# RWKV time mixing and sparse FFN, then SSD with gated FFN

A Trainium2 kernel in raw Bass, and a series of changes to it. Each change is traced through the code, then its result is given.

The kernel carries eight tiles of 256 tokens through two layers: time mixing with a sparse FFN (tile `a`), and an SSD layer with a gated FFN (tile `b`, one tile behind). The first round works on `a` alone, the loop on both, the last round on `b` alone, and each engine runs its own instruction list for each kind of round. PSUM is eight banks whose named fills follow a fixed list: for the n-th fill of a bank `open_bank` waits for `freed` >= n and `wait_freed` for n + 1, so each fill opens only when the one before it has been freed. Counting semaphores such as `lev_ready`, `lev_done`, `var_ready` and `sparse_ready` order the engines, and `did`/`after` order dependent steps within an engine. SP loads weights and tokens, and each load group has its own semaphore.

## The inputs

The reference program's inputs, by name, type and shape:

~~~text
L0_attn_x: float32 [2, 1024, 256]
L0_attn_time_maa_x: float32 [1, 1, 256]
L0_attn_time_maa_w: float32 [1, 1, 256]
L0_attn_time_maa_k: float32 [1, 1, 256]
L0_attn_time_maa_v: float32 [1, 1, 256]
L0_attn_time_maa_r: float32 [1, 1, 256]
L0_attn_time_maa_g: float32 [1, 1, 256]
L0_attn_time_maa_w1: float32 [256, 160]
L0_attn_time_maa_w2: float32 [5, 32, 256]
L0_attn_time_decay: float32 [1, 1, 256]
L0_attn_time_decay_w1: float32 [256, 64]
L0_attn_time_decay_w2: float32 [64, 256]
L0_attn_time_faaaa: float32 [4, 64]
L0_attn_W_r: float32 [256, 256]
L0_attn_W_k: float32 [256, 256]
L0_attn_W_v: float32 [256, 256]
L0_attn_W_g: float32 [256, 256]
L0_attn_W_o: float32 [256, 256]
L0_attn_ln_gamma: float32 [256]
L0_attn_ln_beta: float32 [256]
L0_ffn_w_gate: float32 [256, 1024]
L0_ffn_w_up: float32 [256, 1024]
L0_ffn_w_down: float32 [1024, 256]
L1_attn_w_in: float32 [1024, 256]
L1_attn_w_param: float32 [1032, 256]
L1_attn_w_out: float32 [256, 512]
L1_ffn_w_gate: float32 [1024, 256]
L1_ffn_w_up: float32 [1024, 256]
L1_ffn_w_down: float32 [256, 1024]
~~~

## The kernel

This version passes the check below. Parts that the changes do not touch are left out, as marked.

~~~python
from contextlib import ExitStack
import concourse.bass as bass
from concourse import mybir
F32 = mybir.dt.float32
BF16 = mybir.dt.bfloat16
I8 = mybir.dt.int8
ALU = mybir.AluOpType
ACT = mybir.ActivationFunctionType
AX = mybir.AxisListType
P = 128
TOKENS, BATCH, C = 2048, 2, 256
T = 256
NT = TOKENS // T
NQ = T // P
CH = C // P
HEADS, HD = 4, 64
DMIX, NMIX, DDEC = 32, 5, 64
HID = 1024
SH, SD = 8, 64
SEQ_T = 128
SCH = SEQ_T * SH // P
CHT = P // SH
LN_EPS = 1e-5
GN_EPS = 1e-5 * 8.0 ** 2
DECAY_CAP = 110.0
NEG = -1.0e30
LEVELS = [1, 2, 4, 8, 16, 32, 64]
BLOCKS = {s: sum(CH * T // z for z in (1, 2, 4, 8, 16, 32, 64) if z < s) for s in (1, 2, 4, 8, 16, 32, 64, 128)}
VEC = {n: i for i, n in enumerate(["maa_x", "maa_w", "maa_k", "maa_v", "maa_r", "maa_g", "decay", "bonus", "gamma", "beta"])}
FEAT = {"w": 0, "k": 1, "v": 2, "r": 3, "g": 4}
FILLS = [["xT", "mix_w", "dw", "k", "L0", "k0T", "p3g", "F0"],
         ["p0g", "mix_k", "p1g", "mix_g", "L1", "kv", "p3u", "yT"],
         ["p0u", "mix_r", "p1u", "r", "g", "p2g", "Y0", "s0"],
         ["a", "mix_v", "w", "v", "p2u", "Y1"],
         ["xT1", "csum", "C1", "bt0", "sc1", "ys1", "n1u", "n3u"],
         ["dt", "B0", "res0", "bt1", "sc3", "n0g", "n2g", "s1"],
         ["X0", "B1", "res1", "sc0", "st", "n0u", "n2u", "F1"],
         ["X1", "C0", "csT", "sc2", "ys0", "n1g", "n3g"]]
BANKS = len(FILLS)
RING = BANKS // 2
BANK = {n: b for b, names in enumerate(FILLS) for n in names}
NTH = {n: i + 1 for names in FILLS for i, n in enumerate(names)}
PER = [len(names) for names in FILLS]
LAST_FILLS = ["xT1", "dt", "X0", "X1", "csum", "B0", "B1", "C0", "C1", "n0g", "n0u", "n1g", "n1u", "res0", "res1",
              "csT", "bt0", "bt1", "sc0", "sc2", "sc1", "sc3", "n2g", "n2u", "st", "n3g", "n3u", "ys0", "ys1", "F1",
              "s1"]
FIRST_FILLS = [["xT", "mix_w", "dw", "k", "L0", "k0T"],
               ["mix_k", "L1", "kv", "yT"],
               ["mix_r", "r", "Y0", "s0"],
               ["a", "mix_v", "v", "Y1"],
               ["p0g", "p2g", "g"], ["p0u", "w", "p2u", "F0"], ["p1g", "mix_g", "p3g"], ["p1u", "p3u"]]
FIRST = {n: (b, i + 1) for b, names in enumerate(FIRST_FILLS) for i, n in enumerate(names)}
EXTRA = [len(names) - (PER[b] if b < RING else 0) for b, names in enumerate(FIRST_FILLS)]
FILLED_BEFORE = [EXTRA[b] + (NT * PER[b] + (b == BANK["xT"]) if b < RING else (NT - 1) * PER[b]) for b in range(BANKS)]
class Tile:
    def __init__(self, reg, off=0, first=False, last=False):
        self.reg, self.off, self.first, self.last = reg, off, first, last
    def count(self, per, n):
        return n + per * self.off if self.reg is None else self.reg * per + (n + per * self.off)
    def place(self, name):
        if self.last:
            i = LAST_FILLS.index(name)
            return i % BANKS, FILLED_BEFORE[i % BANKS] + i // BANKS + 1
        if self.first:
            return FIRST[name]
        b = BANK[name]
        return b, self.count(PER[b], NTH[name] + EXTRA[b])
    def at(self):
        return self.off if self.reg is None else self.reg + self.off
    def next(self):
        return Tile(self.reg, self.off + 1)
def build_block(nc, A):
    with ExitStack() as ctx:
        def sb(name, shape, dt=F32):
            return ctx.enter_context(nc.sbuf_tensor(name, shape, dt))
        def sem(name):
            return ctx.enter_context(nc.semaphore(name))
        W = {n: sb("sb_" + n, list(A[n].shape)) for n in A
# ... lines 79 to 89 left out
        X = sb("X", [P, NQ, C])
# ... lines 91 to 105 left out
        S = sb("S", [P, NQ + 1, CH, P])
# ... lines 107 to 124 left out
        BC = sb("BC", [P, 2, SEQ_T, SH])
# ... lines 126 to 143 left out
        psum = ctx.enter_context(nc.psum_tensor("psum", [P, BANKS, 512], F32))
        def ps(t, name):
            return psum[:, t.place(name)[0], :]
# ... lines 147 to 203 left out
        class Steps:
            def __init__(self, eng, s):
                self.eng, self.s, self.n = eng, s, 0
            def did(self, ins):
                self.n += 1
                ins.then_inc(self.s, 1)
                return self.n
            def after(self, n=None):
                if self.n:
                    self.eng.wait_ge(self.s, self.n if n is None else n)
            def restart(self):
                self.after()
# ... lines 216 to 220 left out
        def wait_freed(eng, t, name):
            b, n = t.place(name)
            eng.wait_ge(freed[b], n + 1)
# ... lines 224 to 229 left out
        cs_dram, x_dram = A["cs_dram"], A["x_dram"]
        def rounds(eng, one):
            one(Tile(None, 0, first=True), None)
            with eng.Fori(1, NT) as it:
# ... lines 234 to 236 left out
        def _(sp_):
            def load(names, group):
                for n in names:
                    dst = W[n] if n in ("w_mix2b", "w_dec2") else W[n][:, :]
                    sp_.dma_start(dst, A[n]).then_inc(loads[group], 16)
            def ffn_units(first, end, group):
                for n in ("f_gate", "f_up"):
                    sp_.dma_start(W[n].rearrange("p (h c) -> p h c", h=CH)[:, :, first:end],
                                  A[n].rearrange("p (h c) -> p h c", h=CH)[:, :, first:end]).then_inc(loads[group], 16)
            def tokens(name, first):
                return A[name][bass.ds(first, T), :].rearrange("(q p) c -> p q c", p=P)
            def wait(s, value):
                sp_.wait_ge(s, value)
                sp_.sem_inc(passed, 1)
            def one(a, b, last=False):
                if a:
                    wait(xn_ready, a.count(1, 1))
# ... lines 254 to 276 left out
                                  x_dram.rearrange("(c p d) -> p c d", p=P, d=SD)).then_inc(X_rows, 16)
                    wait(out_ready, b.count(1, 2))
                    sp_.dma_start(tokens("out", b.at() * T), thFB[:, :].rearrange("p (q c) -> p q c", q=NQ)).then_inc(
                        out_stored, 16)
            for s in (X_rows, X_stored, cs_stored, cs_loaded, out_stored):
                sp_.sem_inc(s, 16)
            for s in (x1_saved, out_ready):
                sp_.sem_inc(s, 1)
            sp_.dma_start(X[:, :, :], tokens("x", 0)).then_inc(x_loaded, 16)
            load(["vecs"], "vecs")
            ffn_units(0, 2 * P, "ffn0")
            load(["w_mix1", "w_mix2a", "w_mix2b"], "mix")
            load(["w_dec1", "w_dec2", "w_rkvgo"], "proj")
            ffn_units(2 * P, HID, "ffn0_rest")
            load(["f_down"], "down0")
            one(Tile(None, 0, first=True), None)
            load(["w_dt", "w_X", "w_B", "w_C", "w_res", "w_sout"], "ssd")
            load(["n_gate", "n_up", "n_down"], "ffn1")
            with sp_.Fori(1, NT - 1) as it:
                one(Tile(it), Tile(it, -1))
            one(Tile(None, NT - 1), Tile(None, NT - 2), last=True)
            one(None, Tile(None, NT - 1, last=True))
            sp_.wait_ge(out_stored, 16 * (NT + 1))
        @block.gpsimd
        def _(pool):
            steps = Steps(pool, pool_step)
            def did(ins):
                steps.did(ins)
                steps.after()
            g = nc.gpsimd
            did(g.memset(ident[:, :], 0.0))
            did(g.affine_select(out=ident[:, :], in_=ident[:, :], compare_op=ALU.not_equal, fill=1.0, base=0,
                                pattern=[[-1, P]], channel_multiplier=1))
            did(g.memset(half_neg[:, :], -0.5))
# ... lines 311 to 340 left out
            steps.restart()
            def one(a, b):
                if b:
                    pool.wait_ge(cs_loaded, b.count(64, 80))
                    pool.sem_inc(passed, 1)
                    g.affine_select(out=cs_row[:, :, :], in_=cs_row[:, :, :], compare_op=ALU.is_ge, fill=NEG, base=0,
                                    pattern=[[0, NQ * SCH], [1, P]], channel_multiplier=-1).then_inc(cs_masked, 1)
                if a:
                    rsqrt(a.count(3, 2))
                if b:
                    pool.wait_ge(cs_half_exp, b.count(1, 1))
                    wait_freed(pool, b, "C1")
                    g.tensor_tensor(cs_half[:, :], cs_half[:, :], BC[:, 1, :, :].rearrange("p t h -> p (t h)"),
                                    ALU.mult).then_inc(Cdec_ready, 1)
                if a:
                    rsqrt(a.count(3, 3), head_rstd, head_var, NQ * HEADS)
                    rsqrt(a.count(3, 4))
                steps.restart()
            rounds(pool, one)
        @block.scalar
        def _(act):
            steps = Steps(act, act_step)
            a_ = nc.scalar
            def ffn_tanh(t, name, buf, ready, made=None):
                wait_filled(act, t, name + "g")
                if made:
                    wait_freed(act, t, made + "u")
                a_.activation(buf[:, :], ps(t, name + "g")[:, :], ACT.Tanh, scale=0.5).then_inc(ready, 1)
            def ffn_abs(t, n):
                wait_freed(act, t, f"p{n}u")
                if n >= 2:
                    act.wait_ge(beats_ready, t.count(1, 1))
                i = 2 * (n % 2)
                a_.activation(habs[:, i:i + 2, :], hid[:, 2 * n:2 * n + 2, :], ACT.Abs).then_inc(abs_ready, 1)
            def copy(t, dst, name, parts):
                wait_filled(act, t, name)
                free(a_.activation(dst, ps(t, name)[:, :].rearrange("p (h t) -> p h t", h=parts), ACT.Identity), t, name)
# ... lines 378 to 390 left out
            def xnT_copy(t):
                wait_filled(act, t, "xT")
                free(a_.activation(xnT[:, :, 1:T + 1], ps(t, "xT")[:, :].rearrange("p (h t) -> p h t", h=CH),
                                   ACT.Identity), t, "xT")
            def one(a, b):
# ... lines 396 to 419 left out
                def decay_tanh():
                    wait_filled(act, a, "dw")
                    free(a_.activation(decT, ps(a, "dw")[DDEC:P, 0:T], ACT.Tanh), a, "dw")
                def decay_exp():
# ... lines 424 to 427 left out
                    free(ins, a, "w")
                def block_decays():
                    act.wait_ge(sums_ready, a.count(1, 1))
                    a_.activation(dec[:, :], dec[:, :], ACT.Exp, scale=-1.0).then_inc(dec_ready, 1)
                def receptances():
                    wait_filled(act, a, "r")
                    a_.activation(flat(rT), ps(a, "r")[:, :], ACT.Identity)
                    for h in range(CH):
                        u0 = 2 * VEC["bonus"] + h
                        ins = a_.activation(rU[:, h, :], ps(a, "r")[:, h * T:(h + 1) * T], ACT.Identity,
                                            scale=vec[:, u0:u0 + 1])
                    free(ins, a, "r")
                def gate_tanh():
                    wait_filled(act, a, "g")
                    a_.activation(flat(gT), ps(a, "g")[:, :], ACT.Tanh, scale=0.5).then_inc(g_tanh, 1)
# ... lines 443 to 448 left out
                def others():
                    wait_filled(act, a, "L0")
                    wait_filled(act, a, "L1")
                    for e in range(2):
                        free(a_.activation(other[:, e, :, :].rearrange("p g x -> p (g x)"), lev_pair[0:64, e, 0:CH * NQ * 64],
                                           ACT.Identity), a, f"L{e}")
# ... lines 455 to 457 left out
                def squares():
                    act.wait_ge(yc_ready, a.count(1, 1))
                    a_.activation(flat(ysq), flat(yc), ACT.Square).then_inc(ysq_ready, 1)
                def ffn_tanh_0():
                    wait_filled(act, a, "F0")
                    a_.activation(thF[:, :], ps(a, "F0")[:, :], ACT.Tanh, scale=0.25).then_inc(thF_ready, 1)
                def out_scaled():
                    wait_filled(act, a, "yT")
                    for h in range(CH):
                        g0, b0 = 2 * VEC["gamma"] + h, 2 * VEC["beta"] + h
                        ins = a_.activation(ynT[:, h, :], ps(a, "yT")[:, h * T:(h + 1) * T], ACT.Identity,
                                            scale=vec[:, g0:g0 + 1], bias=vec[:, b0:b0 + 1])
                    free(ins, a, "yT")
                def next_copied():
                    act.wait_ge(carry_ready, a.count(1, 1))
                    xnT_copy(a.next())
# ... lines 474 to 477 left out
                if a and b:
# ... lines 479 to 511 left out
                    ffn_abs(a, 2)
                    ffn_abs(a, 3)
                    ffn_tanh(b, "n0", thB[0], thB_ready)
                    squares()
                    ffn_tanh(b, "n1", thB[1], thB_ready)
                    ffn_tanh_0()
                    out_scaled()
                    ffn_tanh(b, "n2", thB[0], thB_ready, "n0")
                    ffn_tanh(b, "n3", thB[1], thB_ready, "n1")
                    next_copied()
                    ffn_tanh_1()
                elif a:
                    rank_tanh()
                    ffn_tanh(a, "p0", th[0], th_ready)
                    decay_tanh()
                    ffn_tanh(a, "p1", th[1], th_ready)
                    ffn_abs(a, 0)
                    decay_exp()
                    ffn_abs(a, 1)
                    copy(a, kT[:, :, :], "k", CH)
                    receptances()
                    block_decays()
                    copy(a, v[:, :, :], "v", NQ)
                    ffn_tanh(a, "p2", th[0], th_ready, "p0")
                    ffn_tanh(a, "p3", th[1], th_ready, "p1")
                    ffn_abs(a, 2)
                    others()
                    copy(a, k0n[:, :, :], "k0T", NQ)
                    ffn_abs(a, 3)
                    gate_tanh()
                    copy(a, y[:, :, :], "Y0", NQ)
                    squares()
                    out_scaled()
                    ffn_tanh_0()
                    next_copied()
                else:
                    copy(b, xn1T[:, :, :], "xT1", CH)
                    x1_kept()
                    softplus()
                    x_copy(b, 0)
                    x_copy(b, 1)
                    bc(b, "B0", 0, 0)
                    bc(b, "B1", 0, 1)
                    bc(b, "C0", 1, 0)
                    bc(b, "C1", 1, 1)
                    ffn_tanh(b, "n0", thB[0], thB_ready)
                    ffn_tanh(b, "n1", thB[1], thB_ready)
                    act.wait_ge(X_stored, b.count(16, 32))
                    res_tanhs(0)
# ... lines 561 to 570 left out
            a_.activation(head_var[:, :], half_neg[:, :], ACT.Identity)
            act.wait_ge(loads["vecs"], 16)
            xnT_copy(Tile(None, 0, first=True))
            rounds(act, one)
        @block.vector
        def _(dve):
# ... lines 577 to 589 left out
            def norm_stats(src):
# ... lines 591 to 596 left out
                mv = meanvar[:, :].rearrange("p (q two) -> p q two", two=2)
                d.tensor_scalar(var_eps[:, 0:NQ], mv[:, :, 1], LN_EPS, None, ALU.add).then_inc(var_ready, 1)
            def norm_apply(src, dst, rstd_count, ready):
                dve.wait_ge(rstd_ready, rstd_count)
# ... lines 601 to 609 left out
            norm_apply(X, xn, 1, xn_ready)
            dve.wait_ge(loads["vecs"], 16)
            steps.restart()
            def vcol(name, h):
                return vec[:, 2 * VEC[name] + h:2 * VEC[name] + h + 1]
            def hidden(t, name, n, buf, ready, out):
# ... lines 616 to 620 left out
                free(d.tensor_tensor(out[:, 2 * n:2 * n + 2, :].rearrange("p a b -> p (a b)"), buf[:, :],
                                     ps(t, name + "u")[:, :], ALU.mult), t, name + "u")
            def hidden_p(t, n):
                hidden(t, f"p{n}", n, th[n % 2], th_ready, hid)
            def hidden_n(t, n):
                hidden(t, f"n{n}", n, thB[n % 2], thB_ready, hid if t.last else hidB)
            def mix_scaled(t, f):
                wait_filled(dve, t, "mix_" + f)
                for h in range(CH):
                    ins = d.scalar_tensor_tensor(out=mixed[f][:, h, :], in0=ps(t, "mix_" + f)[:, h * T:(h + 1) * T],
                                                 scalar=vcol("maa_" + f, h), in1=dxT[:, h, :],
                                                 op0=ALU.add, op1=ALU.mult)
                    if h == 0:
                        did(ins)
                free(ins, t, "mix_" + f)
            def mix_add(t, f):
                wait_freed(dve, t, "mix_" + f)
                d.tensor_tensor(mixed[f][:, :, :], mixed[f][:, :, :], xnT[:, :, 1:T + 1],
                                ALU.add).then_inc(mix_ready, 1)
            def halves(t, s):
                return t.rearrange("p (b two s) -> p b two s", two=2, s=s)
            def decay_sums(t):
                wait_freed(dve, t, "w")
                did(d.tensor_scalar(block_decay(1), block_decay(1), DECAY_CAP, None, ALU.min))
                for s in LEVELS:
                    after()
                    two = block_decay(s).rearrange("p (b two) -> p b two", two=2)
                    ins = d.tensor_tensor(block_decay(2 * s), two[:, :, 0], two[:, :, 1], ALU.add)
                    if s < LEVELS[-1]:
                        did(ins)
                ins.then_inc(sums_ready, 1)
# ... lines 652 to 664 left out
            def level_step(t, n):
                dve.wait_ge(lev_done, t.count(6, n + 1))
                if n == 0:
                    dve.sem_inc(passed, 1)
                    taken = did(d.copy_predicated(own[:, :, :, :].rearrange("p e g x -> p e (g x)"),
                                                  same[:, :].rearrange("p (e x) -> p e x", e=2), lev_pair[:, :, 0:256]))
                for ins in level_update(t, LEVELS[n]):
                    did(ins)
                if n == 0:
                    after(taken)
                level_take(n, 256 if n == 0 else 0).then_inc(lev_ready, 1)
            def last_update(t):
                wait_filled(dve, t, "L0")
                wait_filled(dve, t, "L1")
                k_ins, q_ins = level_update(t, 64)
                k_ins.then_inc(k0_ready, 1)
                q_ins.then_inc(q0_ready, 1)
            def sparse_compare(t, m, i):
                if i == 0:
                    dve.wait_ge(abs_ready, t.count(4, 2 * m + 2))
                first, count = (0, 3, 5)[i], 3 - i
                did(d.tensor_tensor(beats[:, first:first + count, :], habs[:, i:i + 1, :].to_broadcast([P, count, T]),
                                    habs[:, i + 1:4, :], ALU.is_ge))
                if i == 2:
                    after()
                    if m == 0:
                        dve.sem_inc(beats_ready, 1)
            b3 = beats[:, :, :].rearrange("p (i j) t -> p i j t", j=3)
            def sparse_sums():
                did(d.tensor_tensor(wins[:, 0:2, :], b3[:, :, 0, :], b3[:, :, 1, :], ALU.add))
                did(d.tensor_tensor(wins[:, 2:4, :], beats[:, 1:3, :], beats[:, 3:5, :], ALU.add))
            def sparse_rest():
                after()
                outer = wins[:, 0:4:3, :]
                did(d.tensor_tensor(outer, outer, b3[:, :, 2, :], ALU.add))
                did(d.tensor_tensor(wins[:, 1:3, :], wins[:, 1:3, :], beats[:, 0:6:5, :], ALU.subtract))
            def sparse_count():
                sparse_sums()
                sparse_rest()
            def sparse_select(m):
                after()
                for i, (least, op) in enumerate([(1.5, ALU.is_ge), (0.5, ALU.is_ge), (0.5, ALU.is_le),
                                                 (1.5, ALU.is_le)]):
                    ins = d.scalar_tensor_tensor(out=hid[:, 4 * m + i, :], in0=wins[:, i, :], scalar=least,
                                                 in1=hid[:, 4 * m + i, :], op0=op, op1=ALU.mult)
                    if i < 3:
                        did(ins)
                ins.then_inc(sparse_ready, 1)
            def differences(t):
                wait_freed(dve, t, "xT")
                did(d.tensor_tensor(dxT[:, :, :], xnT[:, :, 0:T], xnT[:, :, 1:T + 1], ALU.subtract))
                after()
                for h in range(CH):
                    ins = d.scalar_tensor_tensor(out=xxxT[:, h, :], in0=dxT[:, h, :], scalar=vcol("maa_x", h),
                                                 in1=xnT[:, h, 1:T + 1], op0=ALU.mult, op1=ALU.add)
                    if h == 0:
                        did(ins)
                ins.then_inc(xxx_ready, 1)
            def one(a, b):
                def state_kept():
                    did(d.tensor_scalar(S[:, 0:1, :, :].rearrange("p z a b -> p (z a b)"),
                                        S[:, NQ:NQ + 1, :, :].rearrange("p z a b -> p (z a b)"),
                                        keep[:, bass.ds(a.at(), 1)], None, ALU.mult))
                def compare(m):
                    for i in range(3):
                        sparse_compare(a, m, i)
                def next_stats():
                    dve.wait_ge(x_loaded, a.count(16, 32))
                    norm_stats(X)
                def next_normed():
                    norm_apply(X, xn, a.count(3, 2), xn_ready)
                    d.tensor_scalar(xnT[:, :, 0:1], xnT[:, :, T:T + 1], keep[:, bass.ds(a.next().at(), 1)], None,
                                    ALU.mult).then_inc(carry_ready, 1)
                def gate_0():
                    dve.wait_ge(g_tanh, a.count(1, 1))
                    free(d.scalar_tensor_tensor(out=flat(gT), in0=flat(gT), scalar=1.0, in1=ps(a, "g")[:, :],
                                                op0=ALU.add, op1=ALU.mult), a, "g")
                def states_0():
                    wait_filled(dve, a, "kv")
                    kv = ps(a, "kv")[:, :].rearrange("p (q h c) -> p q h c", q=NQ, h=CH)
                    for q in range(NQ):
                        if q:
                            after()
                        for h in range(CH):
                            whole = BLOCKS[128] + h * NQ + q
                            for par in range(2):
                                r, cols = slice(64 * par, 64 * par + 64), slice(64 * par, 64 * par + 64)
                                ins = d.scalar_tensor_tensor(out=S[r, q + 1, h, cols], in0=S[r, q, h, cols],
                                                             scalar=dec[r, whole:whole + 1], in1=kv[r, q, h, cols],
                                                             op0=ALU.mult, op1=ALU.add)
                                if (q, h, par) != (NQ - 1, CH - 1, 1):
                                    did(ins)
                    free(ins, a, "kv")
                y3, yc3, ysq3 = (flat(t).rearrange("p (n d) -> p n d", d=HD) for t in (y, yc, ysq))
                def centred():
                    wait_freed(dve, a, "Y0")
                    wait_filled(dve, a, "Y1")
                    free(d.tensor_tensor(flat(y), flat(y), ps(a, "Y1"), ALU.add), a, "Y1")
                    wait_freed(dve, a, "Y1")
                    did(d.tensor_reduce(gsum[:, :], y3, AX.X, ALU.add))
                    after()
# ... lines 766 to 769 left out
                def variances():
                    dve.wait_ge(ysq_ready, a.count(1, 1))
                    did(d.tensor_reduce(gsum[:, :], ysq3, AX.X, ALU.add))
                    after()
                    d.tensor_scalar(head_var[:, :], gsum[:, :], 1.0 / HD, GN_EPS, ALU.mult, ALU.add).then_inc(var_ready, 1)
                def out_normed():
                    dve.wait_ge(rstd_ready, a.count(3, 3))
                    d.tensor_tensor(y3, yc3, head_rstd[:, :].unsqueeze(2).to_broadcast([P, NQ * HEADS, HD]),
                                    ALU.mult).then_inc(yn_ready, 1)
                def ffn_gate_0():
                    dve.wait_ge(thF_ready, a.count(1, 1))
                    free(d.scalar_tensor_tensor(out=thF[:, :], in0=thF[:, :], scalar=1.0, in1=ps(a, "F0")[:, :],
                                                op0=ALU.add, op1=ALU.mult), a, "F0")
                def out_gated():
                    wait_freed(dve, a, "yT")
                    d.tensor_tensor(flat(ygT), flat(ynT), flat(gT), ALU.mult).then_inc(yg_ready, 1)
                def residual_0():
                    wait_filled(dve, a, "s0")
                    wait_freed(dve, a, "F0")
                    free(d.tensor_tensor(thF[:, :], thF[:, :], ps(a, "s0")[:, :], ALU.mult), a, "s0")
                    wait_freed(dve, a, "s0")
                    dve.wait_ge(x1_loaded, a.count(16, 16))
                    d.scalar_tensor_tensor(out=flat(x1), in0=thF[:, :], scalar=0.125, in1=flat(x1),
                                           op0=ALU.mult, op1=ALU.add).then_inc(x1_ready, 1)
                    dve.wait_ge(x1_ready, a.count(1, 1))
                    norm_stats(x1)
                def normed_1():
                    norm_apply(x1, xn1, a.count(3, 4), xn1_ready)
# ... lines 798 to 921 left out
                    hidden_n(b, 3)
                    normed_1()
                    differences(a.next())
                    result()
                elif a:
                    state_kept()
                    mix_scaled(a, "w")
                    mix_add(a, "w")
                    mix_scaled(a, "k")
                    mix_add(a, "k")
                    hidden_p(a, 0)
                    mix_scaled(a, "r")
                    mix_add(a, "r")
                    mix_scaled(a, "v")
                    mix_add(a, "v")
                    hidden_p(a, 1)
                    decay_sums(a)
                    next_stats()
                    compare(0)
                    dve.wait_ge(masks_ready, 1)
                    dve.wait_ge(dec_ready, a.count(1, 1))
                    level_step(a, 0)
                    sparse_sums()
                    level_step(a, 1)
                    sparse_rest()
                    level_step(a, 2)
                    mix_scaled(a, "g")
                    mix_add(a, "g")
                    level_step(a, 3)
                    hidden_p(a, 2)
                    level_step(a, 4)
                    level_step(a, 5)
                    last_update(a)
                    hidden_p(a, 3)
                    sparse_select(0)
                    compare(1)
                    states_0()
                    sparse_count()
                    sparse_select(1)
                    centred()
                    gate_0()
                    variances()
                    out_normed()
                    next_normed()
                    out_gated()
                    ffn_gate_0()
                    residual_0()
                    differences(a.next())
                    normed_1()
                else:
                    prefixes()
                    sums()
                    hidden_n(b, 0)
                    hidden_n(b, 1)
                    res_gate(0)
                    res_gate(1)
                    end_args()
                    B_decayed()
                    decayed_scores(0)
                    decayed_scores(1)
                    hidden_n(b, 2)
# ... lines 983 to 990 left out
        def _(pe):
            t_ = nc.tensor
            def open_bank(t, name):
                b, n = t.place(name)
                pe.wait_ge(freed[b], n)
            def close_bank(ins, t, name):
                ins.then_inc(filled[t.place(name)[0]], 1)
            def project(t, name, parts, first_row=0):
# ... lines 999 to 1008 left out
            def packed(n, width):
                return lambda h, c, w: W[n][:, h * width + c:h * width + c + w]
            def halves_of(t):
                return lambda h: t[:, h, :]
            def hidden_pair(t, name, w, pair, x):
                weights_first(t, name, packed(w, HID), CH, [2 * pair * P, (2 * pair + 1) * P], x)
            def project_p(t, n, suffix):
                hidden_pair(t, f"p{n}{suffix}", {"g": "f_gate", "u": "f_up"}[suffix], n, lambda h: xnT[:, h, 1:T + 1])
            def ffn_p(t, n):
                project_p(t, n, "g")
                project_p(t, n, "u")
            def ffn_n(t, n):
                hidden_pair(t, f"n{n}g", "n_gate", n, halves_of(xn1T))
                hidden_pair(t, f"n{n}u", "n_up", n, halves_of(xn1T))
            def ffn_down(t, name, w, units):
                project(t, name, [(q * C, P, [units[:, m, q * P:(q + 1) * P] for m in range(8)],
                                   [W[w][:, m * C:(m + 1) * C] for m in range(8)]) for q in range(NQ)])
            def down_part(t, q, first, end):
                for m in range(first, end):
                    ins = t_.matmul(ps(t, "F0")[:, q * C:(q + 1) * C], hid[:, m, q * P:(q + 1) * P],
                                    W["f_down"][:, m * C:(m + 1) * C], start=(m == 0), stop=(m == 7))
                return ins
            def ffn_1(t, units):
                wait_freed(pe, t, "n3u")
                ffn_down(t, "F1", "n_down", units)
            def transposes(t, name, src):
                open_bank(t, name)
                for h in range(CH):
                    for q in range(NQ):
                        ins = t_.transpose(ps(t, name)[:, h * T + q * P:h * T + (q + 1) * P],
                                           src[:, q, h * P:(h + 1) * P], ident[:, :])
                close_bank(ins, t, name)
            def mix_four(t):
                for f in "wkrv":
                    open_bank(t, "mix_" + f)
                for h in range(CH):
                    for f in "wkrv":
                        r = slice(32 * FEAT[f], 32 * FEAT[f] + 32)
                        ins = t_.matmul(ps(t, "mix_" + f)[:, h * T:(h + 1) * T], W["w_mix2a"][r, h * P:(h + 1) * P],
                                        aT[r, :], start=True, stop=True)
                        if h == CH - 1:
                            close_bank(ins, t, "mix_" + f)
            def mix_g(t):
                project(t, "mix_g", [(h * T, P, [W["w_mix2b"][:, h * P:(h + 1) * P]], [aT4]) for h in range(CH)])
            def proj(t, f):
# ... lines 1054 to 1073 left out
            def level(t, n):
                pe.wait_ge(lev_ready, t.count(6, n))
                pe.sem_inc(passed, 1)
                level_products(LEVELS[n], rT, 0).then_inc(lev_done, 1)
# ... lines 1078 to 1088 left out
            def y_products(t):
                open_bank(t, "Y0")
                open_bank(t, "Y1")
                for q in range(NQ):
                    for h in range(CH):
                        n = q * C + h * P
                        t_.matmul(ps(t, "Y1")[:, n:n + P], rT[:, h, q * P:(q + 1) * P], S[:, q, h, :],
                                  start=(n == 0), stop=False, skip_group_check=True)
                lo, hi = slice(0, 64), slice(64, P)
                for q in range(NQ):
                    for hd in range(HEADS):
                        e, g, c = hd % 2, (hd // 2) * NQ + q, slice(hd * HD, hd * HD + HD)
                        out = slice(q * C + hd * HD, q * C + hd * HD + HD)
                        t_.matmul(ps(t, "Y0")[lo, out], own[lo, e, g, :], v[lo, q, c], start=True, stop=True,
                                  skip_group_check=True)
                        last_1 = t_.matmul(ps(t, "Y1")[hi, out], own[hi, e, g, :], v[hi, q, c], start=False, stop=True,
                                           skip_group_check=True)
                        last_0 = t_.matmul(ps(t, "Y0")[hi, out], other[:, e, g, :], v[lo, q, c], start=True, stop=True,
                                           skip_group_check=True)
                close_bank(last_0, t, "Y0")
                close_bank(last_1, t, "Y1")
# ... lines 1110 to 1140 left out
            def ssd_y_across(t):
# ... lines 1142 to 1149 left out
                for s in range(NQ):
                    close_bank(ins[s], t, f"ys{s}")
            def loaded(first, group, count):
                if first:
                    pe.wait_ge(loads[group], 16 * count)
            def one(a, b):
                first_a, first_b = not b, a and b and (a.reg is not None)
# ... lines 1157 to 1162 left out
                def gates_0():
                    wait_freed(pe, a, "xT")
                    ffn_p(a, 0)
                def mixes():
# ... lines 1167 to 1173 left out
                def decay_out():
                    wait_freed(pe, a, "dw")
                    project(a, "w", [(h * T, P, [W["w_dec2"][:, h * P:(h + 1) * P]], [decT]) for h in range(CH)])
                def keys():
                    pe.wait_ge(mix_ready, a.count(5, 2))
                    proj(a, "k")
                def gate_mix():
                    wait_freed(pe, a, "a")
                    mix_g(a)
                def receptances():
                    pe.wait_ge(mix_ready, a.count(5, 3))
                    proj(a, "r")
                def values():
                    pe.wait_ge(mix_ready, a.count(5, 4))
                    project(a, "v", [(q * C, P, [mixed["v"][:, h, q * P:(q + 1) * P] for h in range(CH)],
                                      [W["w_rkvgo"][:, 4 * C + h * C:4 * C + (h + 1) * C] for h in range(CH)])
                                     for q in range(NQ)])
                def gate_in():
                    pe.wait_ge(mix_ready, a.count(5, 5))
                    proj(a, "g")
# ... lines 1194 to 1197 left out
                def keys_turned():
                    pe.wait_ge(k0_ready, a.count(1, 1))
                    open_bank(a, "k0T")
                    for q in range(NQ):
                        for h in range(CH):
                            ins = t_.transpose(ps(a, "k0T")[:, q * C + h * P:q * C + (h + 1) * P],
                                               kT[:, h, q * P:(q + 1) * P], ident[:, :])
                    close_bank(ins, a, "k0T")
                def chunk_states():
                    wait_freed(pe, a, "v")
                    pe.sem_inc(passed, 1)
                    wait_freed(pe, a, "k0T")
                    project(a, "kv", [(q * C + h * P, P, [k0n[:, q, h * P:(h + 1) * P]], [v[:, q, h * P:(h + 1) * P]])
                                      for q in range(NQ) for h in range(CH)])
                def outputs():
                    wait_freed(pe, a, "kv")
                    wait_freed(pe, a, "L0")
                    wait_freed(pe, a, "L1")
                    pe.wait_ge(q0_ready, a.count(1, 1))
                    y_products(a)
                def down_0():
                    pe.wait_ge(sparse_ready, a.count(2, 2))
                    ffn_down(a, "F0", "f_down", hid)
                def out_turned():
                    pe.wait_ge(yn_ready, a.count(1, 1))
                    transposes(a, "yT", y)
                def out_0():
                    pe.wait_ge(yg_ready, a.count(1, 1))
                    project(a, "s0", [(q * C, P, [ygT[:, h, q * P:(q + 1) * P] for h in range(CH)],
                                       [W["w_rkvgo"][:, 8 * C + h * C:8 * C + (h + 1) * C] for h in range(CH)])
                                      for q in range(NQ)])
                def next_turned():
                    pe.wait_ge(xn_ready, a.count(1, 2))
                    transposes(a.next(), "xT", xn)
                def turned_1():
                    pe.wait_ge(xn1_ready, b.count(1, 1))
                    transposes(b, "xT1", xn1)
                def steps_and_X0():
                    loaded(first_b, "ssd", 6)
                    wait_freed(pe, b, "xT1")
                    project(b, "dt", [tokens_first("w_dt", SH, q, q * SH) for q in range(NQ)])
# ... lines 1239 to 1291 left out
                if a and b:
# ... lines 1293 to 1335 left out
                    ffn_n(b, 1)
                    down_0()
                    out_turned()
                    ffn_n(b, 2)
                    out_0()
                    ffn_n(b, 3)
                    next_turned()
                    out_1()
                    ffn_1(b, hidB)
                elif a:
                    wait_freed(pe, a, "xT")
                    pe.wait_ge(loads["ffn0"], 32)
                    project_p(a, 0, "g")
                    rank_mix()
                    project_p(a, 0, "u")
                    mixes()
                    decay_in()
                    pe.wait_ge(loads["ffn0_rest"], 32)
                    project_p(a, 1, "g")
                    decay_out()
                    project_p(a, 1, "u")
                    keys()
                    receptances()
                    values()
                    first_levels()
                    gate_mix()
                    level(a, 1)
                    project_p(a, 2, "g")
                    level(a, 2)
                    project_p(a, 2, "u")
                    level(a, 3)
                    project_p(a, 3, "g")
                    level(a, 4)
                    project_p(a, 3, "u")
                    level(a, 5)
                    level_last(a)
                    keys_turned()
                    chunk_states()
                    gate_in()
                    outputs()
                    pe.wait_ge(loads["down0"], 16)
                    pe.wait_ge(sparse_ready, a.count(2, 2))
                    open_bank(a, "F0")
                    down_part(a, 0, 0, 8)
                    down_part(a, 1, 0, 6)
                    out_turned()
                    close_bank(down_part(a, 1, 6, 8), a, "F0")
                    next_turned()
                    out_0()
                else:
                    turned_1()
                    steps_and_X0()
                    X1()
                    carries()
                    for name, w in (("B", "w_B"), ("C", "w_C")):
                        for half in range(2):
                            ssd_proj(b, f"{name}{half}", w, half)
                    ffn_n(b, 0)
                    ffn_n(b, 1)
                    ssd_proj(b, "res0", "w_res", 0)
                    ssd_proj(b, "res1", "w_res", 1)
                    turned_sums()
                    turned_B()
                    scores(0)
# ... lines 1400 to 1448 left out
def kernel(**inputs):
# ... lines 1450 to 1454 left out
    aps = {n: nc.dram_tensor("in_" + n, a.shape, mybir.dt.from_np(a.dtype), kind="ExternalInput").ap()
           for n, a in arrays.items()}
    aps["out"] = nc.dram_tensor("out_tokens", (TOKENS, C), F32, kind="ExternalOutput").ap()
    aps["cs_dram"] = nc.dram_tensor("cs_dram", (T * SH,), F32).ap()
    aps["x_dram"] = nc.dram_tensor("x_dram", (T * SH * SD,), F32).ap()
# ... lines 1460 to 1463 left out
~~~

## The check

Each version is built for the chip and then run in the instruction-level simulator with its race detector on. The run must end, and the outputs must be finite and agree with the reference within bounds. A version can fail by a data race (a PSUM bank conflict among them), a semaphore race, a deadlock, NaN or inf, wrong values, a read of memory that it has not written, or a refusal by the build. The simulator fills memory that was never written with NaN and refuses most reads of bytes that still belong to an earlier tile.

## Change 1, to the kernel above

~~~diff
--- before.py
+++ after.py
@@ -1216,6 +1216,7 @@
                     pe.wait_ge(q0_ready, a.count(1, 1))
                     y_products(a)
                 def down_0():
+                    loaded(first_a, "down0", 1)
                     pe.wait_ge(sparse_ready, a.count(2, 2))
                     ffn_down(a, "F0", "f_down", hid)
                 def out_turned():
@@ -1349,11 +1350,10 @@
                     rank_mix()
                     project_p(a, 0, "u")
                     mixes()
+                    pe.wait_ge(loads["ffn0"], 64)
+                    ffn_p(a, 1)
                     decay_in()
-                    pe.wait_ge(loads["ffn0_rest"], 32)
-                    project_p(a, 1, "g")
                     decay_out()
-                    project_p(a, 1, "u")
                     keys()
                     receptances()
                     values()
~~~

In the first round both `p1` projections move ahead of `decay_in()` behind a wait for 64 on `loads["ffn0"]`, the `ffn0_rest` wait goes, and `down_0` gains a `down0` wait. Two things are to be checked: whether the loads of group `ffn0` raise its semaphore to 64, and whether the `f_gate` and `f_up` columns that `p1` to `p3` read have landed by then.

Each `dma_start` of a weight adds 16 to its group. `ffn_units(0, 2 * P, "ffn0")` runs over `f_gate` and `f_up`: two transfers, 32. The other columns come through `ffn_units(2 * P, HID, "ffn0_rest")`, which raises a different semaphore. The wait before `project_p(a, 0, "g")` asks for that 32. The new one asks for 64, so PE stops for good after `mixes()`.

`hidden_pair` starts `p1` at column 256 and ends `p3` at 1023, while group `ffn0` covers columns 0 to 255. All three pairs read `ffn0_rest` data, and the deleted line was the wait for it. That is a second fault, an unordered read, but those matmuls stand behind the wait for 64 and never issue. The added `loaded` line acts nowhere: the first round does not call `down_0`, and with `b` present `first_a` is false.

With `decay_in()` behind the stop, ACT halts in `decay_tanh()` on `dw`, the third fill of bank 0. Vector gets no `p1` for `hidden_p(a, 1)` and does not reach `next_stats()`, and Pool waits for `var_ready` 2. The program deadlocks.

Verdict: it deadlocks.

Result: the version deadlocked.

~~~text
DeadlockException: Deadlock detected!
simulate(): machine quiescent with 21 timeline(s) still parked — deadlock:
  core 0 I-1431: parked on SemWait { wait: SyncWait { sync_type: semaphore, id: 117, ant_name: Some("loads_ffn0"), wait_mode: sem_ge_imm, wait_value: Some(64), wait_reg: None }, receive_overhead_ns: 12 }
  core 0 I-305: parked on SemWait { wait: SyncWait { sync_type: semaphore, id: 152, ant_name: Some("var_ready"), wait_mode: sem_ge_imm, wait_value: Some(2), wait_reg: None }, receive_overhead_ns: 35 }
  core 0 I-307: parked on DeviceAcquire { device: Engine { engine: Pool, component: WAIT_STAGE }, role: OTHER, parts: DeviceParts { mask: 65535, mode: 0 } }
  core 0 I-309: parked on DeviceAcquire { device: Engine { engine: Pool, component: WAIT_STAGE }, role: OTHER, parts: DeviceParts { mask: 65535, mode: 0 } }
[cut]
~~~

## Change 2, to the kernel above

~~~diff
--- before.py
+++ after.py
@@ -1368,20 +1368,15 @@
                     level(a, 4)
                     project_p(a, 3, "u")
                     level(a, 5)
+                    gate_in()
                     level_last(a)
                     keys_turned()
                     chunk_states()
-                    gate_in()
                     outputs()
-                    pe.wait_ge(loads["down0"], 16)
-                    pe.wait_ge(sparse_ready, a.count(2, 2))
-                    open_bank(a, "F0")
-                    down_part(a, 0, 0, 8)
-                    down_part(a, 1, 0, 6)
+                    down_0()
                     out_turned()
-                    close_bank(down_part(a, 1, 6, 8), a, "F0")
+                    out_0()
                     next_turned()
-                    out_0()
                 else:
                     turned_1()
                     steps_and_X0()
~~~

In the first round `gate_in()` moves ahead of `level_last(a)`, `down_0()` replaces the two-part `F0` product and its `down0` wait, and `out_0()` precedes `next_turned()`. Two things are to be checked: whether `f_down` is ordered before the matmuls of `down_0` that read it, and whether the waits of `gate_in` on `mix_ready` and on the bank of `g` can be met at its new place.

SP issues `load(["f_down"], "down0")` before it enters `one` for tile 0. `next_stats()` waits for `x_loaded` >= 32; the prologue's load of `X` gives 16, and the reload in SP's `one` gives the rest, later on the same queue. Both transfers span 128 partitions and so use all 16 engines. The Trainium skill ("DMA: Bandwidth & Descriptors") states that an engine's semaphore increment lands only after every earlier write of that engine. So 32 means that `f_down` has landed. Vector passes this wait before both `sparse_select` calls, which bring `sparse_ready` to the 2 that `down_0` awaits.

`gate_in` needs `mix_ready` 5, raised by `mix_add(a, "g")`, and bank 4, where `g` follows `p2g`. Vector runs `mix_add(a, "g")` and `hidden_p(a, 2)` before `level_step(a, 4)`, which raises `lev_ready` to the 5 that `level(a, 5)` awaits. Neither step needs anything behind `gate_in`.

`out_0` awaits `out_gated`, which needs `yT` from `out_turned`, already issued. `next_turned` then finds `xn_ready` raised by `next_normed()`.

Verdict: it passes the check.

Result: the version passed the check.

## Change 3, on top of change 2

~~~diff
--- before.py
+++ after.py
@@ -44,11 +44,11 @@
 LAST_FILLS = ["xT1", "dt", "X0", "X1", "csum", "B0", "B1", "C0", "C1", "n0g", "n0u", "n1g", "n1u", "res0", "res1",
               "csT", "bt0", "bt1", "sc0", "sc2", "sc1", "sc3", "n2g", "n2u", "st", "n3g", "n3u", "ys0", "ys1", "F1",
               "s1"]
-FIRST_FILLS = [["xT", "mix_w", "dw", "k", "L0", "k0T"],
+FIRST_FILLS = [["xT", "mix_w", "dw", "k", "L0", "k0T", "F0"],
                ["mix_k", "L1", "kv", "yT"],
-               ["mix_r", "r", "Y0", "s0"],
+               ["mix_r", "r", "g", "Y0", "s0"],
                ["a", "mix_v", "v", "Y1"],
-               ["p0g", "p2g", "g"], ["p0u", "w", "p2u", "F0"], ["p1g", "mix_g", "p3g"], ["p1u", "p3u"]]
+               ["p0g", "p2g"], ["p0u", "w", "p2u"], ["p1g", "mix_g", "p3g"], ["p1u", "p3u"]]
 FIRST = {n: (b, i + 1) for b, names in enumerate(FIRST_FILLS) for i, n in enumerate(names)}
 EXTRA = [len(names) - (PER[b] if b < RING else 0) for b, names in enumerate(FIRST_FILLS)]
 FILLED_BEFORE = [EXTRA[b] + (NT * PER[b] + (b == BANK["xT"]) if b < RING else (NT - 1) * PER[b]) for b in range(BANKS)]
@@ -527,22 +527,22 @@
                     ffn_tanh(a, "p1", th[1], th_ready)
                     ffn_abs(a, 0)
                     decay_exp()
+                    copy(a, kT[:, :, :], "k", CH)
+                    block_decays()
+                    receptances()
+                    copy(a, v[:, :, :], "v", NQ)
                     ffn_abs(a, 1)
-                    copy(a, kT[:, :, :], "k", CH)
-                    receptances()
-                    block_decays()
-                    copy(a, v[:, :, :], "v", NQ)
                     ffn_tanh(a, "p2", th[0], th_ready, "p0")
                     ffn_tanh(a, "p3", th[1], th_ready, "p1")
                     ffn_abs(a, 2)
+                    ffn_abs(a, 3)
                     others()
                     copy(a, k0n[:, :, :], "k0T", NQ)
-                    ffn_abs(a, 3)
                     gate_tanh()
                     copy(a, y[:, :, :], "Y0", NQ)
                     squares()
+                    ffn_tanh_0()
                     out_scaled()
-                    ffn_tanh_0()
                     next_copied()
                 else:
                     copy(b, xn1T[:, :, :], "xT1", CH)
@@ -934,25 +934,27 @@
                     mix_add(a, "r")
                     mix_scaled(a, "v")
                     mix_add(a, "v")
+                    decay_sums(a)
                     hidden_p(a, 1)
-                    decay_sums(a)
                     next_stats()
-                    compare(0)
                     dve.wait_ge(masks_ready, 1)
                     dve.wait_ge(dec_ready, a.count(1, 1))
                     level_step(a, 0)
-                    sparse_sums()
+                    sparse_compare(a, 0, 0)
                     level_step(a, 1)
-                    sparse_rest()
+                    sparse_compare(a, 0, 1)
+                    sparse_compare(a, 0, 2)
                     level_step(a, 2)
                     mix_scaled(a, "g")
                     mix_add(a, "g")
                     level_step(a, 3)
                     hidden_p(a, 2)
                     level_step(a, 4)
+                    sparse_sums()
+                    hidden_p(a, 3)
                     level_step(a, 5)
+                    sparse_rest()
                     last_update(a)
-                    hidden_p(a, 3)
                     sparse_select(0)
                     compare(1)
                     states_0()
@@ -963,8 +965,8 @@
                     variances()
                     out_normed()
                     next_normed()
+                    ffn_gate_0()
                     out_gated()
-                    ffn_gate_0()
                     residual_0()
                     differences(a.next())
                     normed_1()
@@ -1023,11 +1025,6 @@
             def ffn_down(t, name, w, units):
                 project(t, name, [(q * C, P, [units[:, m, q * P:(q + 1) * P] for m in range(8)],
                                    [W[w][:, m * C:(m + 1) * C] for m in range(8)]) for q in range(NQ)])
-            def down_part(t, q, first, end):
-                for m in range(first, end):
-                    ins = t_.matmul(ps(t, "F0")[:, q * C:(q + 1) * C], hid[:, m, q * P:(q + 1) * P],
-                                    W["f_down"][:, m * C:(m + 1) * C], start=(m == 0), stop=(m == 7))
-                return ins
             def ffn_1(t, units):
                 wait_freed(pe, t, "n3u")
                 ffn_down(t, "F1", "n_down", units)
@@ -1216,6 +1213,7 @@
                     pe.wait_ge(q0_ready, a.count(1, 1))
                     y_products(a)
                 def down_0():
+                    loaded(first_a, "down0", 1)
                     pe.wait_ge(sparse_ready, a.count(2, 2))
                     ffn_down(a, "F0", "f_down", hid)
                 def out_turned():
~~~

The first round's `F0` and `g` move to other PSUM banks, the Scalar and Vector orders change, `compare(0)` is spread between level steps, and `down_0` gains a `down0` wait. Two things are to be checked: whether `gate_0` can free the bank of `g` before `y_products` opens `Y0` there, and whether `beats` is complete and `beats_ready` raised before `sparse_sums` and `ffn_abs(a, 2)` need them.

Bank 2 now holds `mix_r`, `r`, `g`, `Y0`, `s0`, so `Y0` is its fourth fill and `open_bank` waits for `freed[2]` >= 4, which takes the release of `g`. `gate_in()` fills `g` before `level_last(a)`, and `gate_tanh` only reads it. The free is in `gate_0`, which Vector runs after `centred()`.

`centred()` begins with `wait_freed(dve, a, "Y0")`, a wait for 5. ACT frees `Y0` in `copy(a, y[:, :, :], "Y0", NQ)`, which needs `filled[2]` at 4, and PE closes `Y0` at the end of `y_products`. So PE waits for the free of `g`, which is behind `centred()`; `centred()` waits for ACT's copy; ACT waits for PE's fill. `freed[2]` stays at 3.

The `beats` order holds. The parts of the comparison write slots 0 to 2, 3 to 4 and 5, and the last calls `after()` and raises `beats_ready` to 1. `sparse_sums()` follows only after `level_step(a, 4)`, and `ffn_abs(a, 2)` awaits that 1. Everything up to `y_products` can run, and there the three engines stop in a deadlock.

Verdict: it deadlocks.

Result: the version deadlocked.

~~~text
DeadlockException: Deadlock detected!
simulate(): machine quiescent with 12 timeline(s) still parked — deadlock:
  Core 0: PE waits for ACT, ACT waits for PE.
  The program has branches, so an instruction said to be still to come may never run.
  Core 0: PE is stuck at I-1662 (EventSemaphore, just before kernel.py:1092): freed2 (Sem110) is 3 and must be >= 4. ACT I-412 (Activation, kernel.py:377) would add 1, but ACT is stuck at it; 14 more instructions would add to it.
  Core 0: ACT is stuck at I-412 (Activation, kernel.py:377): filled2 (Sem102) is 3 and must be >= 4. PE I-1690 (Matmult, kernel.py:1103) would add 1, but comes 28 instructions after I-1662, where PE is stuck; 13 more instructions would add to it.
[cut]
~~~

## Change 4, on top of change 2

~~~diff
--- before.py
+++ after.py
@@ -44,11 +44,11 @@
 LAST_FILLS = ["xT1", "dt", "X0", "X1", "csum", "B0", "B1", "C0", "C1", "n0g", "n0u", "n1g", "n1u", "res0", "res1",
               "csT", "bt0", "bt1", "sc0", "sc2", "sc1", "sc3", "n2g", "n2u", "st", "n3g", "n3u", "ys0", "ys1", "F1",
               "s1"]
-FIRST_FILLS = [["xT", "mix_w", "dw", "k", "L0", "k0T"],
+FIRST_FILLS = [["xT", "mix_w", "dw", "k", "L0", "k0T", "F0"],
                ["mix_k", "L1", "kv", "yT"],
                ["mix_r", "r", "Y0", "s0"],
                ["a", "mix_v", "v", "Y1"],
-               ["p0g", "p2g", "g"], ["p0u", "w", "p2u", "F0"], ["p1g", "mix_g", "p3g"], ["p1u", "p3u"]]
+               ["p0g", "p2g", "g"], ["p0u", "w", "p2u"], ["p1g", "mix_g", "p3g"], ["p1u", "p3u"]]
 FIRST = {n: (b, i + 1) for b, names in enumerate(FIRST_FILLS) for i, n in enumerate(names)}
 EXTRA = [len(names) - (PER[b] if b < RING else 0) for b, names in enumerate(FIRST_FILLS)]
 FILLED_BEFORE = [EXTRA[b] + (NT * PER[b] + (b == BANK["xT"]) if b < RING else (NT - 1) * PER[b]) for b in range(BANKS)]
@@ -527,22 +527,22 @@
                     ffn_tanh(a, "p1", th[1], th_ready)
                     ffn_abs(a, 0)
                     decay_exp()
+                    copy(a, kT[:, :, :], "k", CH)
+                    block_decays()
+                    receptances()
+                    copy(a, v[:, :, :], "v", NQ)
                     ffn_abs(a, 1)
-                    copy(a, kT[:, :, :], "k", CH)
-                    receptances()
-                    block_decays()
-                    copy(a, v[:, :, :], "v", NQ)
                     ffn_tanh(a, "p2", th[0], th_ready, "p0")
                     ffn_tanh(a, "p3", th[1], th_ready, "p1")
                     ffn_abs(a, 2)
+                    ffn_abs(a, 3)
                     others()
                     copy(a, k0n[:, :, :], "k0T", NQ)
-                    ffn_abs(a, 3)
                     gate_tanh()
                     copy(a, y[:, :, :], "Y0", NQ)
                     squares()
+                    ffn_tanh_0()
                     out_scaled()
-                    ffn_tanh_0()
                     next_copied()
                 else:
                     copy(b, xn1T[:, :, :], "xT1", CH)
@@ -950,9 +950,11 @@
                     level_step(a, 3)
                     hidden_p(a, 2)
                     level_step(a, 4)
+                    sparse_sums()
+                    hidden_p(a, 3)
                     level_step(a, 5)
+                    sparse_rest()
                     last_update(a)
-                    hidden_p(a, 3)
                     sparse_select(0)
                     compare(1)
                     states_0()
@@ -963,8 +965,8 @@
                     variances()
                     out_normed()
                     next_normed()
+                    ffn_gate_0()
                     out_gated()
-                    ffn_gate_0()
                     residual_0()
                     differences(a.next())
                     normed_1()
@@ -1023,11 +1025,6 @@
             def ffn_down(t, name, w, units):
                 project(t, name, [(q * C, P, [units[:, m, q * P:(q + 1) * P] for m in range(8)],
                                    [W[w][:, m * C:(m + 1) * C] for m in range(8)]) for q in range(NQ)])
-            def down_part(t, q, first, end):
-                for m in range(first, end):
-                    ins = t_.matmul(ps(t, "F0")[:, q * C:(q + 1) * C], hid[:, m, q * P:(q + 1) * P],
-                                    W["f_down"][:, m * C:(m + 1) * C], start=(m == 0), stop=(m == 7))
-                return ins
             def ffn_1(t, units):
                 wait_freed(pe, t, "n3u")
                 ffn_down(t, "F1", "n_down", units)
@@ -1216,6 +1213,7 @@
                     pe.wait_ge(q0_ready, a.count(1, 1))
                     y_products(a)
                 def down_0():
+                    loaded(first_a, "down0", 1)
                     pe.wait_ge(sparse_ready, a.count(2, 2))
                     ffn_down(a, "F0", "f_down", hid)
                 def out_turned():
~~~

The first round's `F0` moves to the bank of `k0T`, several Scalar and Vector steps are reordered, a second `sparse_sums()` and `sparse_rest()` are added, and `down_0` gains a `down0` wait. Two things are to be checked: whether `wins` holds the right counts when `sparse_select(0)` reads it, and whether `F0` can open after `k0T` and be freed before the next `xT`.

`compare(0)` still fills all six `beats` slots before the level steps, and `compare(1)` rewrites them only after `sparse_select(0)`. The second `sparse_sums()` assigns `wins[:, 0:2, :]` and `wins[:, 2:4, :]` from `beats` alone, so all four rows start afresh and nothing of the first correction stays. It stands later in Vector's queue, behind the wait in `mix_add(a, "g")` for the free that `mix_scaled(a, "g")` makes on Vector after the first `sparse_rest()`. The second `sparse_rest()` calls `after()` and corrects each row once. `sparse_select(0)` calls `after()` again and reads those counts. `ffn_abs(a, 1)` now follows `block_decays()` and the copy of `v` on ACT, but Vector runs `decay_sums(a)` before `compare(0)` and PE fills `v` ahead of `first_levels()`, so `abs_ready` still reaches the 2 that `compare(0)` awaits.

`F0` is the seventh fill of bank 0 and opens at `freed[0]` >= 7, when ACT has copied `k0T`. `chunk_states` already awaits that copy, ahead of `down_0()`. The next `xT` gets number 1 + 8 - 1 = 8, so it needs `F0` freed.

`ffn_gate_0()` frees `F0` once ACT's `ffn_tanh_0()` has raised `thF_ready`, whose own wait is for the fill by `down_0()`. `out_gated()` follows it on Vector, and `out_0()` awaits `yg_ready` before `next_turned()`. The new `down0` wait asks for the 16 that one load gives.

Verdict: it passes the check.

Result: the version passed the check.

## Change 5, on top of change 4

~~~diff
--- before.py
+++ after.py
@@ -46,9 +46,9 @@
               "s1"]
 FIRST_FILLS = [["xT", "mix_w", "dw", "k", "L0", "k0T", "F0"],
                ["mix_k", "L1", "kv", "yT"],
-               ["mix_r", "r", "Y0", "s0"],
-               ["a", "mix_v", "v", "Y1"],
-               ["p0g", "p2g", "g"], ["p0u", "w", "p2u"], ["p1g", "mix_g", "p3g"], ["p1u", "p3u"]]
+               ["mix_r", "r", "g", "Y0", "s0"],
+               ["a", "mix_v", "w", "v", "Y1"],
+               ["p0g", "mix_g", "p2g"], ["p0u", "p2u"], ["p1g", "p3g"], ["p1u", "p3u"]]
 FIRST = {n: (b, i + 1) for b, names in enumerate(FIRST_FILLS) for i, n in enumerate(names)}
 EXTRA = [len(names) - (PER[b] if b < RING else 0) for b, names in enumerate(FIRST_FILLS)]
 FILLED_BEFORE = [EXTRA[b] + (NT * PER[b] + (b == BANK["xT"]) if b < RING else (NT - 1) * PER[b]) for b in range(BANKS)]
@@ -289,9 +289,9 @@
             load(["w_dec1", "w_dec2", "w_rkvgo"], "proj")
             ffn_units(2 * P, HID, "ffn0_rest")
             load(["f_down"], "down0")
-            one(Tile(None, 0, first=True), None)
             load(["w_dt", "w_X", "w_B", "w_C", "w_res", "w_sout"], "ssd")
             load(["n_gate", "n_up", "n_down"], "ffn1")
+            one(Tile(None, 0, first=True), None)
             with sp_.Fori(1, NT - 1) as it:
                 one(Tile(it), Tile(it, -1))
             one(Tile(None, NT - 1), Tile(None, NT - 2), last=True)
@@ -934,16 +934,16 @@
                     mix_add(a, "r")
                     mix_scaled(a, "v")
                     mix_add(a, "v")
+                    decay_sums(a)
                     hidden_p(a, 1)
-                    decay_sums(a)
                     next_stats()
-                    compare(0)
                     dve.wait_ge(masks_ready, 1)
                     dve.wait_ge(dec_ready, a.count(1, 1))
                     level_step(a, 0)
-                    sparse_sums()
+                    sparse_compare(a, 0, 0)
                     level_step(a, 1)
-                    sparse_rest()
+                    sparse_compare(a, 0, 1)
+                    sparse_compare(a, 0, 2)
                     level_step(a, 2)
                     mix_scaled(a, "g")
                     mix_add(a, "g")
~~~

The first round's `g`, `w` and `mix_g` move to other PSUM banks, the `ssd` and `ffn1` loads precede the first round, and `compare(0)` is spread between level steps. Two things are to be checked: whether `mix_scaled(a, "g")` can free its bank before `p2g` opens there ahead of `level(a, 2)`, and whether `gate_0` can free the bank of `g` before `y_products` opens `Y0`.

Bank 4 now holds `p0g`, `mix_g`, `p2g`. `p2g` is the third fill and opens at `freed[4]` >= 3: `p0g` and `mix_g` must both be freed. PE fills `mix_g` in `gate_mix()`, runs `level(a, 1)` and then opens `p2g` in `project_p(a, 2, "g")`. `level(a, 2)` comes after that.

`mix_g` is freed by `mix_scaled(a, "g")`, which Vector runs after `level_step(a, 2)`. That step waits for `lev_done` >= 3, and the third increment belongs to `level(a, 2)`. So PE at `p2g` waits for Vector's free with `freed[4]` at 2, Vector at `level_step(a, 2)` waits for `lev_done` 3 with 2 reached, and the product that would give it is behind `p2g` on PE. ACT joins them in `ffn_tanh(a, "p2", th[0], th_ready, "p0")`, waiting for the same fill.

`g` before `Y0` in bank 2 is a second fault: `gate_0` stands behind `centred()`, which needs `Y0` filled and freed. PE would meet it only in `outputs()`, far behind `p2g`. The earlier SP loads give neither engine its missing count, so the round deadlocks.

Verdict: it deadlocks.

Result: the version deadlocked.

~~~text
DeadlockException: Deadlock detected!
simulate(): machine quiescent with 33 timeline(s) still parked — deadlock:
  core 0 I-1534: parked on DeviceAcquire { device: Engine { engine: PE, component: WAIT_STAGE }, role: OTHER, parts: DeviceParts { mask: 65535, mode: 0 } }
  core 0 I-1534: parked on SemWait { wait: SyncWait { sync_type: semaphore, id: 112, ant_name: Some("freed4"), wait_mode: sem_ge_imm, wait_value: Some(3), wait_reg: None }, receive_overhead_ns: 29 }
  core 0 I-1535: parked on DeviceAcquire { device: Engine { engine: PE, component: WAIT_STAGE }, role: OTHER, parts: DeviceParts { mask: 65535, mode: 0 } }
  core 0 I-1536: parked on DeviceAcquire { device: Engine { engine: PE, component: WAIT_STAGE }, role: OTHER, parts: DeviceParts { mask: 65535, mode: 0 } }
[cut]
~~~

## Change 6, on top of change 4

~~~diff
--- before.py
+++ after.py
@@ -934,16 +934,16 @@
                     mix_add(a, "r")
                     mix_scaled(a, "v")
                     mix_add(a, "v")
+                    decay_sums(a)
                     hidden_p(a, 1)
-                    decay_sums(a)
                     next_stats()
-                    compare(0)
                     dve.wait_ge(masks_ready, 1)
                     dve.wait_ge(dec_ready, a.count(1, 1))
                     level_step(a, 0)
-                    sparse_sums()
+                    sparse_compare(a, 0, 0)
                     level_step(a, 1)
-                    sparse_rest()
+                    sparse_compare(a, 0, 1)
+                    sparse_compare(a, 0, 2)
                     level_step(a, 2)
                     mix_scaled(a, "g")
                     mix_add(a, "g")
@@ -1213,7 +1213,6 @@
                     pe.wait_ge(q0_ready, a.count(1, 1))
                     y_products(a)
                 def down_0():
-                    loaded(first_a, "down0", 1)
                     pe.wait_ge(sparse_ready, a.count(2, 2))
                     ffn_down(a, "F0", "f_down", hid)
                 def out_turned():
~~~

In the first round `decay_sums(a)` moves ahead of `hidden_p(a, 1)`, the three parts of `compare(0)` replace the earlier `sparse_sums()` and `sparse_rest()` between level steps, and `down_0` loses its `down0` wait. Two things are to be checked: whether `f_down` is ordered before the matmuls of `down_0`, and whether `beats` is complete before `sparse_sums` and `beats_ready` is raised before `ffn_abs(a, 2)`.

`down_0` keeps one wait of its own, `sparse_ready` >= 2, which Vector raises with `sparse_select(0)` and `sparse_select(1)`. Before both it runs `next_stats()` and waits for `x_loaded` >= 32. The prologue's `X` load supplies 16. The other 16 come with the reload in SP's `one`, queued after `load(["f_down"], "down0")`. Both transfers have 128 partitions, hence 16 engines each, and the Trainium skill ("DMA: Bandwidth & Descriptors") has each engine's increment land after all its earlier writes. The chain from `f_down` to the matmuls is closed.

`sparse_compare(a, 0, 0)` waits for `abs_ready` 2, raised by `ffn_abs(a, 1)`. ACT needs `p1u` freed for that, and `hidden_p(a, 1)` stands earlier on Vector; it also needs `sums_ready`, which the moved `decay_sums(a)` raises.

The three parts write slots 0 to 2, 3 to 4 and 5. The last calls `after()` and then raises `beats_ready` to 1, so all six are complete. `sparse_sums()` follows `level_step(a, 4)`, and `ffn_abs(a, 2)` overwrites `habs` only after that 1. `level_step(a, 1)`, in between, needs `level(a, 1)`, which precedes `p2g` on PE.

Verdict: it passes the check.

Result: the version passed the check.

## Change 7, on top of change 4

~~~diff
--- before.py
+++ after.py
@@ -541,8 +541,8 @@
                     gate_tanh()
                     copy(a, y[:, :, :], "Y0", NQ)
                     squares()
+                    out_scaled()
                     ffn_tanh_0()
-                    out_scaled()
                     next_copied()
                 else:
                     copy(b, xn1T[:, :, :], "xT1", CH)
@@ -934,16 +934,16 @@
                     mix_add(a, "r")
                     mix_scaled(a, "v")
                     mix_add(a, "v")
+                    decay_sums(a)
                     hidden_p(a, 1)
-                    decay_sums(a)
                     next_stats()
-                    compare(0)
                     dve.wait_ge(masks_ready, 1)
                     dve.wait_ge(dec_ready, a.count(1, 1))
                     level_step(a, 0)
-                    sparse_sums()
+                    sparse_compare(a, 0, 0)
                     level_step(a, 1)
-                    sparse_rest()
+                    sparse_compare(a, 0, 1)
+                    sparse_compare(a, 0, 2)
                     level_step(a, 2)
                     mix_scaled(a, "g")
                     mix_add(a, "g")
~~~

In the first round `out_scaled()` precedes `ffn_tanh_0()`, `decay_sums(a)` precedes `hidden_p(a, 1)`, and the parts of `compare(0)` replace the earlier `sparse_sums()` and `sparse_rest()`. Two things are to be checked: whether `yT` can be filled before `thF_ready` is raised for `ffn_gate_0`, and whether `beats` is complete before the remaining `sparse_sums` and `beats_ready` is raised before `ffn_abs(a, 2)` overwrites `habs`.

ACT now waits for `yT` in `out_scaled()` before `ffn_tanh_0()` raises `thF_ready`. PE fills `yT` in `out_turned()`, behind `down_0()`, and needs `yn_ready` 1 and bank 1 free of `kv`. Vector supplies these with `out_normed()` and `states_0()`, both ahead of `ffn_gate_0()`. So `yT` arrives without `thF_ready`; ACT scales it, finds `F0` filled by the earlier `down_0()`, and raises `thF_ready`. `ffn_gate_0()` then frees `F0`. `out_gated()` finds `yT` freed and raises `yg_ready` for `out_0()`, which precedes `next_turned()` and its eighth fill of bank 0.

`sparse_compare(a, 0, 0)` waits for `abs_ready` 2 from `ffn_abs(a, 1)`, which needs `p1u` freed by the earlier `hidden_p(a, 1)`. `block_decays()`, ahead of it on ACT, has its `sums_ready` from `decay_sums(a)`.

Slots 0 to 2, 3 to 4 and 5 of `beats` are written in turn, and part 2 runs `after()` before raising `beats_ready` to 1. `sparse_sums()` follows behind `level_step(a, 4)`, and `ffn_abs(a, 2)` awaits the 1 before it overwrites `habs`.

Verdict: it passes the check.

Result: the version passed the check.
